# A change to a kernel

A Trainium2 kernel in raw Bass. Each change is traced through the code before it is run; then its result is given, and at the end why.

## The inputs

From the reference program:

~~~python
kernel_name = 'mk_pixart_seq_d2_seqx_r2_33bc91'
~~~

The reference program's inputs, by name, type and shape:

~~~text
x: float32 [8, 512, 512]
ctx_1024: float32 [8, 77, 512]
cond_1024: float32 [8, 512]
L0_xcond_Wq: float32 [512, 512]
L0_xcond_bq: float32 [512]
L0_xcond_Wkv: float32 [512, 1024]
L0_xcond_bkv: float32 [1024]
L0_xcond_Wp: float32 [512, 512]
L0_xcond_bp: float32 [512]
L0_xcond_Wss_q: float32 [512, 1024]
L0_xcond_bss_q: float32 [1024]
L0_xcond_Wss_kv: float32 [512, 1024]
L0_xcond_bss_kv: float32 [1024]
L1_xcond_W_mod: float32 [512, 3072]
L1_xcond_b_mod: float32 [3072]
L1_xcond_W_qkv: float32 [512, 1536]
L1_xcond_b_qkv: float32 [1536]
L1_xcond_W_proj: float32 [512, 512]
L1_xcond_b_proj: float32 [512]
L1_xcond_W_qc: float32 [512, 512]
L1_xcond_b_qc: float32 [512]
L1_xcond_W_kvc: float32 [512, 1024]
L1_xcond_b_kvc: float32 [1024]
L1_xcond_W_cproj: float32 [512, 512]
L1_xcond_b_cproj: float32 [512]
L1_xcond_W_mlp1: float32 [512, 2048]
L1_xcond_b_mlp1: float32 [2048]
L1_xcond_W_mlp2: float32 [2048, 512]
L1_xcond_b_mlp2: float32 [512]
~~~

## The kernel

This version passes the check below. Parts that the changes do not touch are left out, as marked.

~~~python
from contextlib import ExitStack
from dataclasses import dataclass
from concourse import mybir
F32 = mybir.dt.float32
F32R = mybir.dt.float32r
ALU = mybir.AluOpType
ACT = mybir.ActivationFunctionType
AX_X = mybir.AxisListType.X
P = 128
B, N, D = 8, 512, 512
S = 77
NH, HD = 16, 32
# ... lines 13 to 25 left out
SEQ = [(b, g) for b in range(B) for g in range(G)]
LAST = len(SEQ)
# ... lines 28 to 66 left out
        self.banks, self.free, self.given, self.of, self.before = list(banks), free, 0, {}, {}
# ... lines 68 to 70 left out
        before, self.free[bk], self.of[key] = self.free.get(bk), freed_at, bk
        self.before[key] = before
        return bk, before
def braid(*generators):
    left = [g for g in generators if g is not None]
    while left:
        for g in list(left):
            if next(g, StopIteration) is StopIteration:
                left.remove(g)
        if left:
            yield
def weave(*generators):
    for _ in braid(*generators):
        pass
def after(steps, generator):
    for _ in range(steps):
        yield
    yield from generator
# ... lines 89 to 101 left out
class Program:
# ... lines 103 to 145 left out
    def ring(self, *banks):
        return Turns(banks, self.banks_free)
# ... lines 148 to 153 left out
    def slots(self, name, ring, n, dmas=1):
        return SlotsDone([self.count(f"dma_{name}{i}", len(range(i, n, ring)), 16 * dmas) for i in range(ring)])
# ... lines 156 to 197 left out
class Norm:
    STEPS, HEAD = 1 + NT + 1 + NT + KC, 1 + NT + 1 + NT
    def __init__(self, k, source, source_ready, eps, mods, mods_ready, buffers, rings, first=1):
        self.k, self.source, self.source_ready, self.eps, self.mods, self.mods_ready = k, source, source_ready, eps, mods, mods_ready
# ... lines 202 to 207 left out
        self.wide = k.count("scalar_norm_float32", B * KC if mods else 0)
# ... lines 209 to 211 left out
    def ring(self, b):
        return self.rings[b >= self.first]
# ... lines 214 to 222 left out
    def vector(self, e, dve, b):
# ... lines 224 to 241 left out
        for c in range(KC):
            i = b * KC + c
            dve.wait_ge(*self.hi(i))
            wide = k.wides[k.wide_turns.of[self, i]][:] if self.mods else k.bank[:, self.ring(b).of[self, i], :]
            e.tensor_tensor(xl[:, c, :], wide, raw(xh[:, c, :]), ALU.subtract).then_inc(self.lo.sem, 1)
            yield
    def gpsimd(self, e, pool, b):
# ... lines 249 to 252 left out
        e.tensor_scalar(k.norm_rstd[:], k.norm_mean_var[:, :, 1], self.eps, None, ALU.add).then_inc(self.rstd.sem, 1)
# ... lines 254 to 257 left out
    def tensor(self, e, pe, b):
# ... lines 259 to 261 left out
        for c in range(KC):
            i = b * KC + c
            pe.wait_ge(*self.normed(b * NT + NT - 1))
            bk, before = self.ring(b).take((self, i), self.wide(i) if self.mods else self.lo(i))
# ... lines 266 to 271 left out
    def scalar(self, e, act, b, *parts_free):
# ... lines 273 to 278 left out
        if self.mods and b == 0:
            act.wait_ge(*self.mods_ready)
        for c in range(KC):
            i = b * KC + c
            bank = k.bank[:, self.ring(b).of[self, i], :]
            act.wait_ge(*self.turned(i))
            if self.mods:
                sc, sh = (MODS.index(m) for m in self.mods)
# ... lines 287 to 296 left out
def three_products(pairs):
    return [(l, r) for lh, ll, rh, rl in pairs for l, r in ((lh, rh), (lh, rl), (ll, rh))]
def product(e, out_ap, pairs, at_once=3):
    terms = three_products(pairs)
# ... lines 301 to 321 left out
class Prepare:
    def __init__(self, k, w):
# ... lines 324 to 347 left out
        self.results, self.chains = k.ring(0, 1, 2, 3), k.ring(6, 7)
# ... lines 349 to 398 left out
    def run(self, s, following):
# ... lines 400 to 403 left out
        def modulations(*sources):
            for i in sources:
                yield from s.modulation(i)
        s.begin()
        s.statistics()
        yield from braid(s.context(0), after(2, splits(1, 0, G)), after(2, modulations(0)))
        yield from braid(s.keys(0), splits(1, G, G), after(1, modulations(1)))
        yield from braid(s.values(0), modulations(2, 3), some(10, following))
        yield from braid(s.context(1), some(4, following))
        yield from braid(some(9, following), splits(0, 0, 2 * G))
        yield from s.keys(1)
        yield from s.values(1)
    def late(self, s):
        for i in range(EARLY, len(SOURCES)):
            yield from s.modulation(i)
        s.gates()
    def sync(self, e, sp):
# ... lines 421 to 449 left out
        def keys(j):
            yield from self.store_keys(e, sp, j) if j else idle(2 * G)()
        def values(j):
            yield from self.store_values(e, sp, j) if j else idle(TT)()
# ... lines 454 to 471 left out
    def gpsimd(self, e, pool):
# ... lines 473 to 498 left out
        def keys(j):
            yield from idle(2 * G)() if j else self.store_keys(e, pool, j)
        def values(j):
            yield from idle(TT)() if j else self.store_values(e, pool, j)
# ... lines 503 to 591 left out
    def tensor(self, e, pe):
# ... lines 593 to 603 left out
        def modulation(i):
            ring = self.mod_ring(i)
            bk, before = ring.take(("mod", i), self.mod_copied(i))
# ... lines 607 to 616 left out
            bk, before = ring.take(("mod turned", i), self.mod_made(i))
# ... lines 618 to 676 left out
        k = self.k
        def begin():
            act.wait_ge(*self.cond_loaded(0))
            e.activation(self.silu[:], self.cond[:], ACT.Exp, scale=-1.0).then_inc(self.exped.sem, 1)
            act.wait_ge(*self.bias_turned(0))
            e.copy(k.bias_cols[:], k.bank[:, self.chains.of["bias"], 0:N_BIAS]).then_inc(self.bias_copied.sem, 1)
        def modulation(i):
            act.wait_ge(*self.mod_product(i))
            if i >= 2:
                act.wait_ge(*self.mod_turned(i - 2))
            e.copy(self.mod_rows[i % 2][:], k.bank[:, self.mod_ring(i).of["mod", i], 0:P]).then_inc(self.mod_copied.sem, 1)
            for _ in range(3):
                yield
        def gates():
            act.wait_ge(*self.gates_turned(0))
            e.copy(self.gate_turned[:], k.bank[:, self.late_ring.of["gates"], 0:P]).then_inc(self.gates_copied.sem, 1)
        def context(j):
            for _ in range(1 + TT):
                yield
            xh, _ = self.parts
            if j:
                act.wait_ge(*self.mod_made(1))
                act.wait_ge(*self.vp(TT - 1))
            for c in range(KC):
                for w, (t0, t1) in enumerate(((0, FULL), (FULL, TT))):
                    i, n = 2 * (j * KC + c) + w, sum(self.rows(t) for t in range(t0, t1))
                    act.wait_ge(*self.turned(i))
                    if j:
                        act.wait_ge(*self.t_lo(KC - 1))
                    e.activation(self.xT[:, c, t0 * P:t0 * P + n], k.bank[:, self.results.of["context", i], 0:n],
                                 ACT.Copy).then_inc(self.t_wide.sem, 1)
                act.wait_ge(*self.t_wide(i))
                if j:
                    for b in range(B):
                        e.activation(self.xT[:, c, b * S:(b + 1) * S], self.xT[:, c, b * S:(b + 1) * S], ACT.Identity,
                                     bias=k.mod_col[:, 3, c, b:b + 1],
                                     scale=k.mod_col[:, 2, c, b:b + 1]).then_inc(self.modulated.sem, 1)
                    act.wait_ge(*self.modulated(c * B + B - 1))
                e.copy(xh[:, c, :], self.xT[:, c, :]).then_inc(self.t_hi.sem, 1)
                yield
        def keys(j):
            bcol = BIAS_AT[("L0_bkv", "L1_b_kvc")[1 - j]]
            act.wait_ge(*self.bias_copied(0))
            for w in range(2 * G):
                i, col = j * 2 * G + w, bcol + w // 2
                act.wait_ge(*self.kp(i))
                tile, before = self.key_slot(j, w)
                if before:
                    act.wait_ge(*before)
                e.activation(tile[:, 0, :], k.bank[:, self.results.of["key", i], 0:HALF], ACT.Identity,
                             bias=k.bias_cols[:, col:col + 1], scale=1.0).then_inc(self.k_hi.sem, 1)
                yield
        return PrepareSteps(begin, modulation, gates, lambda p: self.w.split_hi(e, act, p), context=context, keys=keys)
@dataclass
class ContextSteps:
    split: object = nothing
    load_keys: object = nothing
    load_diagonals: object = nothing
    load_values: object = nothing
    load_base: object = nothing
    add_base: object = nothing
    fetch: object = idle(1)
    turn: object = idle(Norm.STEPS)
    query: object = idle(4)
    maxima: object = idle(NT)
    max_rows: object = idle(1)
    attend: object = idle(GH)
    finish: object = idle(6)
    project: object = idle(4 * NT)
    values: object = nothing
class CrossAttention:
    LEAD, MAX, ROWS = 4, 3, 2
    HEADS_KEPT = 6
    def __init__(self, k, w, name, layer, tail, first_banks, first_turns, x_in, x_ready, x_out, eps, mods, mods_ready, wq, bq, wp, bp, at):
        self.k, self.w, self.name, self.layer, self.tail = k, w, name, layer, tail
        self.x_in, self.x_out, self.wq, self.bq, self.wp, self.bp, self.at = x_in, x_out, wq, bq, wp, bp, at
        self.products, self.first_products = k.ring(4, 5), k.ring(*first_banks)
        self.scores, self.max_banks, self.pairs = k.ring(0, 1), k.ring(2, 3), k.ring(6, 7)
        self.norm = Norm(k, x_in, x_ready, eps, mods, mods_ready, 1, (k.ring(*first_turns), self.pairs), 2)
        n, c = LAST, k.count
        self.bias_loaded = c("dma_projection_bias", 1, 16)
        self.key_ones, self.diagonal_zeros = c("vector_key_ones", 2), c("pool_diagonal_zeros", 2)
        self.k_loaded, self.v_loaded = k.slots("key_stack", 2, B, 3), k.slots("values", 2, B)
        self.d_loaded = k.slots("key_diagonals", 2, B, 2 * GH)
        self.q_product = c("tensor_queries", n)
        self.q_hi, self.q_lo = c("scalar_queries_hi", n), c("vector_queries_lo", n)
        self.q_stored, self.q_stacked = k.slots("query_store", 2, n), k.slots("query_stack", 4, n, 3)
        self.smax, self.negmax = c("tensor_scores_for_max", n * NT), c("vector_negated_maxima", n * NT)
        self.rows_turned = c("tensor_turned_maxima", n)
        self.row_hi, self.row_lo = c("scalar_max_row_hi", n), c("vector_max_row_lo", n)
        self.rows_put = k.slots("max_rows", 4, n, 2)
        self.score, self.exp = c("tensor_scores_by_key", n * GH), c("scalar_exponentials", n * GH)
        self.av, self.summed = c("tensor_value_sums", n), c("tensor_exponential_sums", n)
        self.heads_copied, self.heads_hi = c("scalar_heads_float32", n), c("scalar_heads_hi", n)
        self.sums_turned, self.inverted = c("vector_sums_turned", n), c("vector_reciprocals", n)
        self.spread, self.normalised = c("vector_reciprocals_spread", n), c("vector_normalised_heads", n)
        self.heads_lo = c("vector_heads_lo", n)
        self.x_loaded, self.x_stored = c("dma_x_rows", B, 16), c("dma_x_out", B, 16)
        self.based, self.projected = c("pool_residual_bases", B * NT), c("tensor_projections", B * NT)
        self.added = c("vector_residuals", B * NT)
        self.place()
    def place(self):
        k, at, name = self.k, self.at, self.name
        self.q = [k.at(f"{name}_query_stack{i}", [ST_MAX, GH, N], s_at(o), F32R) for i, o in enumerate(at["q"])]
        self.keys = [k.at(f"{name}_key_stack{i}", [ST_MAX, NH, S], o, F32R) for i, o in enumerate(at["keys"])]
        self.diagonals = [k.at(f"{name}_key_diagonals{i}", [P, G, 2, GH * S], o, F32R) for i, o in enumerate(at["diagonals"])]
        self.v = [k.at(f"{name}_values{i}", [S, D], s_at(at["v"] + 2 * i)) for i in range(2)]
        self.bias_tile = k.at(f"{name}_projection_bias", [P, D], OUTS + 8 * KB)
        self.p = k.at(f"{name}_exponentials", [S, self.HEADS_KEPT, N], s_at(at["p"]))
        self.w_q = k.pair(f"{name}_w_q", [P, KC, D], s_at(at["w_q"]), s_at(at["w_q"] + 8))
        self.w_p = k.pair(f"{name}_w_p", [P, KC, D], s_at(at["w_p"]), s_at(at["w_p"] + 8))
    def set_freed(self, parts, q, keys, diagonals, v, bias, p, o, wide, rows, x, context, negated=()):
        self.freed_parts, self.freed_q, self.freed_p, self.freed_v, self.freed_bias = parts, q, p, v, bias
        self.freed_keys, self.freed_diagonals = keys, diagonals
        self.freed_o, self.freed_wide, self.freed_rows, self.freed_negated, self.freed_x = o, wide, rows, negated, x
        self.context_stored = context
    def query_ring(self, n):
        return self.first_products if n < 2 else self.products
    def add_query_weights(self, *freed):
        self.wq_at = len(self.w.pieces)
        for m in range(G):
            self.w.columns(self.wq, m, self.w_q, m, *freed)
    def add_projection_weights(self, *freed):
        self.wp_at = len(self.w.pieces)
        for c in range(KC):
            self.w.chunk(self.wp, c, self.w_p, *freed)
    def run(self, s, following, beside=None):
        turning = {}
        def quarter(n):
            b, g = SEQ[n][0] + 1, SEQ[n][1]
            if b == B:
                return None
            if g == 0:
                turning[b] = s.turn(b)
                return after(1, some(1, turning[b]))
            if g == 1:
                return some(NT + 1, turning[b])
            if g == 2:
                return after(1, some(NT, turning[b]))
            return after(2, turning[b]) if g == 3 else None
        def splits():
            for m in range(G):
                s.split(self.wq_at + m)
                yield
        def base(b):
            s.load_base(b)
            yield
        yield from braid(s.turn(0), after(Norm.HEAD, splits()))
        for n in range(2):
            yield from braid(s.query(n), quarter(n))
        s.load_diagonals(0)
        weave(s.fetch(0))
        weave(s.fetch(1))
        yield from braid(s.query(2), s.maxima(0), quarter(2))
        yield from braid(s.query(3), s.maxima(1), s.max_rows(0), quarter(3))
        weave(s.fetch(2))
        s.load_keys(0)
        s.load_values(0)
        yield from braid(s.maxima(2), s.max_rows(1))
        s.load_diagonals(1)
        for n, (b, g) in enumerate(SEQ):
# ... lines 838 to 843 left out
            side = []
# ... lines 845 to 847 left out
            if g > 0 and b > 0:
                tiles = (0, 1, 2, 1)[g]
                part = after(4 if g == 1 else 0, some(tiles * 4, projecting))
                side += [part] * tiles
            if g == 0 and b > 0:
                side.append(after(1, base(b - 1)))
            if g == 0 and b > 0 and beside:
                side.append(after(1, some(3, beside)))
            m = n + self.LEAD
            asking = s.query(m) if m < LAST else None
            if asking and m % G == 0:
                asking = after(2, asking)
            if n >= LAST - G - 1:
                side.append(some((1, 4, 4, 4, 1)[n - LAST], following))
            yield from braid(s.attend(n), asking, asking if g >= 2 else None,
                             after(1, s.fetch(n + 3)) if n + 3 < LAST else None,
                             s.maxima(n + self.MAX) if n + self.MAX < LAST else None,
                             s.max_rows(n + self.ROWS) if n + self.ROWS < LAST else None,
                             s.finish(n - 1) if n else None, quarter(m) if m < LAST else None, *side)
            if g == 0 and b + 1 < B:
                s.load_values(b + 1)
        s.values(LAST - 1)
        s.load_base(B - 1)
        yield from s.finish(LAST - 1)
        yield from some(self.tail, following)
        s.add_base(B - 1)
        yield from s.project(B - 1)
    def sync(self, e, sp):
# ... lines 876 to 913 left out
        def load_base(b):
# ... lines 915 to 919 left out
            e.dma_start(k.x[:], self.x_in[b].rearrange("(t p) d -> p t d", p=P)).then_inc(self.x_loaded.sem, 16)
# ... lines 921 to 940 left out
        def max_rows(n):
            sp.wait_ge(*self.row_hi(n))
            sp.wait_ge(*self.row_lo(n))
            for w in range(2):
                e.dma_start(raw(self.q[n % 4][ST + w:ST + w + 1].rearrange("a h (t q) -> a (h t) q", q=P)),
                            raw(k.mr[n % 2][:, w, :])).then_inc(self.rows_put.sem(n), 16)
            yield
# ... lines 948 to 953 left out
        return ContextSteps(lambda p: self.w.stage(e, sp, p + Weights.AHEAD), load_keys, load_diagonals, load_values,
                            load_base, fetch=fetch, turn=lambda b: self.norm.sync(e, sp, b), query=query, max_rows=max_rows,
                            project=project)
    def gpsimd(self, e, pool):
# ... lines 958 to 968 left out
        return ContextSteps(load_diagonals=load_diagonals, add_base=add_base,
                            turn=lambda b: self.norm.gpsimd(e, pool, b))
    def vector(self, e, dve):
# ... lines 972 to 987 left out
        def maxima(n):
            if n >= 2:
                dve.wait_ge(*self.rows_turned(n - 2))
            else:
                for done in self.freed_negated:
                    dve.wait_ge(*done)
            for t in range(NT):
                i = n * NT + t
                bk = self.max_banks.of["max", i]
                dve.wait_ge(*self.smax(i))
                e.tensor_reduce(k.nm[n % 2][:, t:GH * NT:NT],
                                k.bank[:, bk, 0:GH * S].rearrange("p (h k) -> p h k", k=S),
                                AX_X, ALU.max, negate=True).then_inc(self.negmax.sem, 1)
                yield
        def max_rows(n):
            bk = self.max_banks.of["rows", n]
            dve.wait_ge(*self.row_hi(n))
            e.tensor_tensor(k.mr[n % 2][:, 1, :], k.bank[0:GH * NT, bk, 0:P], raw(k.mr[n % 2][:, 0, :]),
                            ALU.subtract).then_inc(self.row_lo.sem, 1)
            yield
        def finish(n):
            b, g = SEQ[n]
            yield
            dve.wait_ge(*self.summed(n))
            e.transpose(k.turned[:], k.bank[:, self.pairs.of["sums", n], :]).then_inc(self.sums_turned.sem, 1)
            yield
            dve.wait_ge(*self.sums_turned(n))
            e.reciprocal(k.inverse[:], k.turned[:, 0:N:HD]).then_inc(self.inverted.sem, 1)
            yield
            dve.wait_ge(*self.inverted(n))
            e.transpose(k.turned[:].rearrange("p (a b) -> p a b", b=HD),
                        k.inverse[:].unsqueeze(2).broadcast_to([P, N // HD, HD])).then_inc(self.spread.sem, 1)
            yield
            w = k.o_wide[n % 2]
            dve.wait_ge(*self.spread(n))
            dve.wait_ge(*self.heads_copied(n))
            e.tensor_tensor(w[:], w[:], k.turned[:], ALU.mult).then_inc(self.normalised.sem, 1)
            yield
            yield
            o = k.o[n % 6]
            dve.wait_ge(*self.heads_hi(n))
            e.tensor_tensor(o[:, 1, :], w[:], raw(o[:, 0, :]), ALU.subtract).then_inc(self.heads_lo.sem, 1)
        def project(b):
            for t in range(NT):
# ... lines 1032 to 1034 left out
                bk = self.products.of["project", i]
# ... lines 1036 to 1039 left out
        return ContextSteps(split=lambda p: self.w.split_lo(e, dve, p), load_keys=load_keys,
                            turn=lambda b: self.norm.vector(e, dve, b),
                            query=query, maxima=maxima, max_rows=max_rows, finish=finish, project=project)
    def tensor(self, e, pe):
        k = self.k
        (qh, ql), (ph, pl) = self.w_q, self.w_p
        def query(n):
            b, g = SEQ[n]
            xh, xl = self.norm.parts(b)
# ... lines 1049 to 1052 left out
            pe.wait_ge(*self.norm.ready(b))
            f = slice(g * P, (g + 1) * P)
            mm = yield from product(e, k.bank[:, bk, :], [(qh[:, c, f], ql[:, c, f], xh[:, c, :], xl[:, c, :]) for c in range(KC)])
            mm.then_inc(self.q_product.sem, 1)
            yield
        def maxima(n):
            b, g = SEQ[n]
            pe.wait_ge(*self.q_lo(n))
            pe.wait_ge(*self.d_loaded(b))
            out, diagonals = k.outs[n % 2], self.diagonals[b % 2]
            for t in range(NT):
                i, r = n * NT + t, slice(t * P, (t + 1) * P)
                bk, before = self.max_banks.take(("max", i), self.negmax(i))
                if before:
                    pe.wait_ge(*before)
                whole(product(e, k.bank[:, bk, 0:GH * S], [(out[:, 0, r], out[:, 1, r], diagonals[:, g, 0, :],
                                                            diagonals[:, g, 1, :])])).then_inc(self.smax.sem, 1)
                yield
        def max_rows(n):
            bk, before = self.max_banks.take(("rows", n), self.row_lo(n))
            if before:
                pe.wait_ge(*before)
            pe.wait_ge(*self.negmax(n * NT + NT - 1))
            e.transpose(k.bank[0:GH * NT, bk, 0:P], k.nm[n % 2][:], k.ident[:]).then_inc(self.rows_turned.sem, 1)
            yield
        def attend(n):
            b, g = SEQ[n]
            pe.wait_ge(*self.q_stacked(n))
            pe.wait_ge(*self.rows_put(n))
            pe.wait_ge(*self.k_loaded(b))
            pe.wait_ge(*self.key_ones(min(b, 1)))
            for h in range(GH):
                i = n * GH + h
                bk, before = self.scores.take(("score", i), self.exp(i))
                if before:
                    pe.wait_ge(*before)
                e.matmul(k.bank[0:S, bk, :], self.keys[b % 2][0:ST_MAX, g * GH + h, :], self.q[n % 4][0:ST_MAX, h, :],
                         start=True, stop=True).then_inc(self.score.sem, 1)
                yield
                if h == 0 and n > 0:
                    values(n - 1)
        def values(n):
            b, g = SEQ[n]
            bk, before = self.pairs.take(("heads", n), self.heads_copied(n))
# ... lines 1097 to 1104 left out
            bk, before = self.pairs.take(("sums", n), self.sums_turned(n))
# ... lines 1106 to 1111 left out
        def project(b):
            for t in range(NT):
# ... lines 1114 to 1116 left out
                bk, before = self.products.take(("project", i), self.added(i))
# ... lines 1118 to 1120 left out
                mm = yield from product(e, k.bank[:, bk, :], [(o[c][:, 0, r], o[c][:, 1, r], ph[:, c, :], pl[:, c, :]) for c in range(KC)])
                mm.then_inc(self.projected.sem, 1)
                yield
        return ContextSteps(turn=lambda b: self.norm.tensor(e, pe, b), query=query, maxima=maxima, max_rows=max_rows,
                            attend=attend, project=project, values=values)
    def scalar(self, e, act):
        k = self.k
        def turn(b):
            return self.norm.scalar(e, act, b, *((self.q_product(b * G - 1),) if b else self.freed_parts))
# ... lines 1130 to 1143 left out
        def max_rows(n):
            act.wait_ge(*self.rows_turned(n))
            if n >= 2:
                act.wait_ge(*self.rows_put(n - 2))
            else:
                for done in self.freed_rows:
                    act.wait_ge(*done)
            e.activation(k.mr[n % 2][:, 0, :], k.bank[0:GH * NT, self.max_banks.of["rows", n], 0:P],
                         ACT.Copy).then_inc(self.row_hi.sem, 1)
            yield
        def attend(n):
            for h in range(GH):
                i = n * GH + h
                if i >= self.HEADS_KEPT:
                    act.wait_ge(*self.summed((i - self.HEADS_KEPT) // GH))
                else:
                    for done in self.freed_p:
                        act.wait_ge(*done)
                act.wait_ge(*self.score(i))
                e.activation(self.p[:, i % self.HEADS_KEPT, :], k.bank[0:S, self.scores.of["score", i], :], ACT.Exp,
                             scale=SCALE).then_inc(self.exp.sem, 1)
                yield
        def finish(n):
            b, g = SEQ[n]
            yield
            act.wait_ge(*self.av(n))
            if n >= 2:
                act.wait_ge(*self.heads_lo(n - 2))
            else:
                for done in self.freed_wide:
                    act.wait_ge(*done)
            e.copy(k.o_wide[n % 2][:], k.bank[:, self.pairs.of["heads", n], :]).then_inc(self.heads_copied.sem, 1)
            for _ in range(4):
                yield
            act.wait_ge(*self.normalised(n))
            if n >= 6:
                act.wait_ge(*self.projected(((n - 6) // G) * NT + NT - 1))
            else:
                for done in self.freed_o:
                    act.wait_ge(*done)
            e.copy(k.o[n % 6][:, 0, :], k.o_wide[n % 2][:]).then_inc(self.heads_hi.sem, 1)
            yield
        return ContextSteps(split=lambda p: self.w.split_hi(e, act, p), turn=turn, query=query, max_rows=max_rows,
                            attend=attend, finish=finish)
@dataclass
class QkvSteps:
    begin: object = nothing
    split: object = nothing
    turn: object = idle(Norm.STEPS)
    product: object = nothing
    value: object = nothing
class Qkv:
    STEPS_AT = {0: 1, 2: 2, 3: 2, 4: 1, 5: 2, 6: 2, 7: 1}
    def __init__(self, k, w, x_in, x_ready, mods_ready):
        self.k, self.w = k, w
        self.proj, self.turns = k.ring(5, 0, 1), k.ring(6, 7)
        self.norm = Norm(k, x_in, x_ready, 1e-6, ("a_scale", "a_shift"), mods_ready, 2, (k.ring(2, 3), self.turns))
# ... lines 1201 to 1218 left out
    def run(self, s, following):
# ... lines 1220 to 1224 left out
        yield from braid(s.turn(0), after(Norm.HEAD, splits()))
# ... lines 1226 to 1245 left out
    def sync(self, e, sp):
# ... lines 1247 to 1261 left out
        return QkvSteps(begin, lambda p: self.w.stage(e, sp, p + Weights.AHEAD), lambda b: self.norm.sync(e, sp, b), product, value)
    def gpsimd(self, e, pool):
        return QkvSteps(turn=lambda b: self.norm.gpsimd(e, pool, b))
    def vector(self, e, dve):
# ... lines 1266 to 1283 left out
        return QkvSteps(split=lambda p: self.w.split_lo(e, dve, p), turn=lambda b: self.norm.vector(e, dve, b),
                        product=product, value=value)
    def tensor(self, e, pe):
        k = self.k
        def qk(b, m):
            i, f = b * 2 * G + m, slice((m % G) * P, (m % G + 1) * P)
            (wh, wl), (xh, xl) = self.w_qkv[m // G], self.norm.parts(b)
            pe.wait_ge(*self.norm.ready(b))
# ... lines 1292 to 1297 left out
        def value(b, t):
            i, r = b * NT + t, slice(t * P, (t + 1) * P)
            (wh, wl), (xh, xl) = self.w_qkv[2], self.norm.parts(b)
# ... lines 1301 to 1306 left out
        return QkvSteps(turn=lambda b: self.norm.tensor(e, pe, b), product=qk, value=value)
    def scalar(self, e, act):
        k = self.k
        def turn(b):
            return self.norm.scalar(e, act, b, *((self.v_product((b - 1) * NT - 1),) if b >= 2 else self.freed_parts[b]))
# ... lines 1312 to 1325 left out
class SelfSteps:
    split: object = nothing
    fetch: object = nothing
    load_values: object = nothing
    load_base: object = nothing
    add_base: object = nothing
    maxima: object = idle(GH * NT)
    max_rows: object = idle(1)
    attend: object = idle(GH * NT)
    finish: object = idle(15)
    project: object = idle(4 * NT)
    values: object = nothing
    sum_pair: object = nothing
class SelfAttention:
    FETCH, MAX, ROWS = 3, 2, 1
    def __init__(self, k, w, x_in, x_out, wp):
        self.k, self.w, self.x_in, self.x_out, self.wp = k, w, x_in, x_out, wp
        n, c = LAST, k.count
        self.key_ones = c("vector_self_key_ones", 4)
        self.q_fetched, self.k_fetched = k.slots("self_query_stack", 4, n, 3), k.slots("self_key_stack", 4, n, 3)
        self.v_loaded = k.slots("self_values", 3, n)
        self.smax, self.negmax = c("tensor_scores_for_max", n * GH * NT), c("vector_negated_maxima", n * GH * NT)
        self.rows_turned = c("tensor_turned_maxima", n)
        self.row_hi, self.row_lo = c("scalar_max_row_hi", n), c("vector_max_row_lo", n)
        self.rows_put = k.slots("self_max_rows", 4, n, 2)
        self.score, self.exp = c("tensor_scores_by_key", n * NT * GH), c("scalar_exponentials", n * NT * GH)
        self.av, self.summed = c("tensor_value_sums", n * NT), c("tensor_exponential_sums", n * 2)
        self.paired = c("pool_exponential_pairs", n * 2)
        self.heads_copied, self.heads_hi = c("scalar_heads_float32", n), c("scalar_heads_hi", n)
        self.sums_turned, self.inverted = c("vector_sums_turned", n), c("vector_reciprocals", n)
        self.spread, self.normalised = c("vector_reciprocals_spread", n), c("vector_normalised_heads", n)
        self.heads_lo = c("vector_heads_lo", n)
        self.x_loaded, self.x_stored = c("dma_x_rows", B, 16), c("dma_x_out", B, 16)
        self.gate_loaded = c("dma_self_gate", B, 32)
        self.based, self.projected = c("pool_residual_bases", B * NT), c("tensor_projections", B * NT)
        self.gated, self.added = c("vector_gated_rows", B * NT), c("pool_residuals", B * NT)
        self.scores, self.max_banks, self.products = k.ring(0, 1), k.ring(2, 3, 4), k.ring(5)
        self.heads, self.sums = k.ring(6), k.ring(7)
        self.q = [k.at(f"self_query_stack{i}", [ST_MAX, GH, N], s_at(at), F32R) for i, at in enumerate((0, 16, 80, 48))]
        self.keys = [k.at(f"self_key_stack{i}", [ST_MAX, GH, N], s_at(at + 8), F32R) for i, at in enumerate((0, 16, 80, 48))]
        self.p = [k.at(f"self_exponentials{i}", [P, GH, N], s_at(at)) for i, at in enumerate((32, 40, 64, 72))]
        self.w_p = k.pair("self_w_p", [P, KC, D], s_at(96), s_at(104))
        self.v = [k.at(f"self_values{i}", [P, NT, P], at) for i, at in enumerate((s_at(114), s_at(112), OUTS + 8 * KB))]
        self.gated_rows = k.at("self_gated_rows", [P, D], OUTS + 10 * KB)
        self.gate = k.at("self_gate_and_bias", [P, 2, D], WIDE)
    def add_weights(self, *freed):
        self.wp_at = len(self.w.pieces)
        for c in range(KC):
            self.w.chunk(self.wp, c, self.w_p, *freed)
    def set_freed(self, stack, p, v, gated, gate, gates_stored, qk_stored, v_stored, o, wide, rows, negated, x):
        self.freed_stack, self.freed_p, self.freed_v, self.freed_gated = stack, p, v, gated
        self.freed_gate, self.gates_stored, self.qk_stored, self.v_stored = gate, gates_stored, qk_stored, v_stored
        self.freed_o, self.freed_wide, self.freed_rows, self.freed_negated, self.freed_x = o, wide, rows, negated, x
    def run(self, s, following):
        for n in range(self.FETCH):
            s.fetch(n)
        s.load_values(0)
        yield
        yield from s.maxima(0)
        yield from braid(s.maxima(1), after(4, s.max_rows(0)))
        for n, (b, g) in enumerate(SEQ):
            if n < G:
                s.split(self.wp_at + n)
            if n + 1 < LAST:
                s.load_values(n + 1)
            if n + self.FETCH < LAST:
                s.fetch(n + self.FETCH)
            side = []
            if g == 1 and b > 0:
                s.add_base(b - 1)
                projecting = s.project(b - 1)
            if g > 0 and b > 0:
                tiles = (0, 1, 2, 1)[g]
                part = after(4 if g == 1 else 0, some(tiles * 4, projecting))
                side += [part] * tiles
            if n >= LAST - G - 1:
                side.append(some((1, 5, 3, 6, 8)[n - LAST], following))
            yield from braid(s.attend(n), s.maxima(n + self.MAX) if n + self.MAX < LAST else None,
                             after(2, s.max_rows(n + self.ROWS)) if n + self.ROWS < LAST else None,
                             s.finish(n - 1) if n else None, *side)
            if g == 0 and b > 0:
                s.load_base(b - 1)
        s.values(LAST - 1, NT - 1)
        s.sum_pair(LAST - 1, 1)
        s.load_base(B - 1)
        yield from s.finish(LAST - 1)
        yield from some(12, following)
        s.add_base(B - 1)
        yield from s.project(B - 1)
    def sync(self, e, sp):
        k = self.k
        def load_values(n):
            b, g = SEQ[n]
            if n >= 3:
                sp.wait_ge(*self.av((n - 3) * NT + NT - 1))
            else:
                for done in self.freed_v[n]:
                    sp.wait_ge(*done)
            for done in self.v_stored(b):
                sp.wait_ge(*done)
            e.dma_start(self.v[n % 3][:], k.v_self[b, :, g * P:(g + 1) * P].rearrange("(t p) d -> p t d", p=P)).then_inc(
                self.v_loaded.sem(n), 16)
        def load_base(b):
            if b > 0:
                sp.wait_ge(*self.x_stored(b - 1))
            else:
                for done in self.freed_x + self.freed_gate + self.gates_stored:
                    sp.wait_ge(*done)
            e.dma_start(k.x[:], self.x_in[b].rearrange("(t p) d -> p t d", p=P)).then_inc(self.x_loaded.sem, 16)
            for w in range(2):
                e.dma_start(self.gate[:, w, :], k.gate_rows[0, w, b].partition_broadcast(P)).then_inc(self.gate_loaded.sem, 16)
        def fetch(n):
            b, g = SEQ[n]
            if n >= 4:
                sp.wait_ge(*self.score(((n - 4) * NT + NT - 1) * GH + GH - 1))
            else:
                for done in self.freed_stack[n]:
                    sp.wait_ge(*done)
            for done in self.qk_stored(b, g):
                sp.wait_ge(*done)
            for r, s in enumerate((0, 1, 0)):
                e.dma_start(raw(self.q[n % 4][r * HD:(r + 1) * HD, :, :]), k.q_parts["self"][b, g, s].rearrange(
                    "(h p) t -> p h t", p=HD)).then_inc(self.q_fetched.sem(n), 16)
            for r, s in enumerate((0, 0, 1)):
                e.dma_start(raw(self.keys[n % 4][r * HD:(r + 1) * HD, :, :]), k.k_self[b, g, s].rearrange(
                    "(h p) t -> p h t", p=HD)).then_inc(self.k_fetched.sem(n), 16)
        def max_rows(n):
            sp.wait_ge(*self.row_hi(n))
            sp.wait_ge(*self.row_lo(n))
            for w in range(2):
                e.dma_start(raw(self.q[n % 4][ST + w:ST + w + 1].rearrange("a h (t q) -> a (h t) q", q=P)),
                            raw(k.mr[n % 2][:, w, :])).then_inc(self.rows_put.sem(n), 16)
            yield
        def project(b):
            for _ in range(4 * NT - 1):
                yield
            sp.wait_ge(*self.added(b * NT + NT - 1))
            e.dma_start(self.x_out[b].rearrange("(t p) d -> p t d", p=P), k.x[:]).then_inc(self.x_stored.sem, 16)
            yield
        return SelfSteps(lambda p: self.w.stage(e, sp, p + Weights.AHEAD), fetch, load_values, load_base,
                         max_rows=max_rows, project=project)
    def gpsimd(self, e, pool):
        k = self.k
        def add_base(b):
            pool.wait_ge(*self.x_loaded(b))
            pool.wait_ge(*self.gate_loaded(b))
            for t in range(NT):
                e.tensor_tensor(k.x[:, t, :], k.x[:, t, :], self.gate[:, 1, :], ALU.add).then_inc(self.based.sem, 1)
        def attend(n):
            for kt in range(NT):
                for h in range(GH):
                    yield
                    if h == 1:
                        if kt:
                            values(n, kt - 1)
                        elif n:
                            values(n - 1, NT - 1)
# ... lines 1483 to 1497 left out
        return SelfSteps(add_base=add_base, attend=attend, project=project, values=values)
    def vector(self, e, dve):
# ... lines 1500 to 1506 left out
        def maxima(n):
            if n >= 2:
                dve.wait_ge(*self.rows_turned(n - 2))
            else:
                for done in self.freed_negated:
                    dve.wait_ge(*done)
            for t in range(NT):
                for h in range(GH):
                    i = (n * NT + t) * GH + h
                    dve.wait_ge(*self.smax(i))
                    e.tensor_reduce(k.nm[n % 2][:, h * NT + t:h * NT + t + 1], k.bank[:, self.max_banks.of["max", i], :],
                                    AX_X, ALU.max, negate=True).then_inc(self.negmax.sem, 1)
                    yield
        def max_rows(n):
            dve.wait_ge(*self.row_hi(n))
            e.tensor_tensor(k.mr[n % 2][:, 1, :], k.bank[0:GH * NT, self.max_banks.of["rows", n], 0:P],
                            raw(k.mr[n % 2][:, 0, :]), ALU.subtract).then_inc(self.row_lo.sem, 1)
            yield
        def finish(n):
            for _ in range(10):
                yield
            dve.wait_ge(*self.summed(2 * n + 1))
            e.transpose(k.turned[:], k.bank[:, self.sums.of["sums", n], :]).then_inc(self.sums_turned.sem, 1)
            yield
            dve.wait_ge(*self.sums_turned(n))
            e.reciprocal(k.inverse[:], k.turned[:, 0:N:HD]).then_inc(self.inverted.sem, 1)
            yield
            dve.wait_ge(*self.inverted(n))
            e.transpose(k.turned[:].rearrange("p (a b) -> p a b", b=HD),
                        k.inverse[:].unsqueeze(2).broadcast_to([P, N // HD, HD])).then_inc(self.spread.sem, 1)
            yield
            w = k.o_wide[n % 2]
            dve.wait_ge(*self.spread(n))
            dve.wait_ge(*self.heads_copied(n))
            e.tensor_tensor(w[:], w[:], k.turned[:], ALU.mult).then_inc(self.normalised.sem, 1)
            yield
            yield
            o = k.o[n % 6]
            dve.wait_ge(*self.heads_hi(n))
            e.tensor_tensor(o[:, 1, :], w[:], raw(o[:, 0, :]), ALU.subtract).then_inc(self.heads_lo.sem, 1)
        def project(b):
            for t in range(NT):
# ... lines 1549 to 1558 left out
                e.tensor_tensor(self.gated_rows[:], k.bank[:, self.products.of["project", i], :], self.gate[:, 0, :],
                                ALU.mult).then_inc(self.gated.sem, 1)
                yield
        return SelfSteps(lambda p: self.w.split_lo(e, dve, p), fetch, maxima=maxima, max_rows=max_rows, finish=finish,
                         project=project)
    def tensor(self, e, pe):
        k = self.k
        ph, pl = self.w_p
        def maxima(n):
            pe.wait_ge(*self.q_fetched(n))
            pe.wait_ge(*self.k_fetched(n))
            for t in range(NT):
                for h in range(GH):
                    i = (n * NT + t) * GH + h
                    bk, before = self.max_banks.take(("max", i), self.negmax(i))
                    if before:
                        pe.wait_ge(*before)
                    e.matmul(k.bank[:, bk, :], self.q[n % 4][0:ST, h, t * P:(t + 1) * P], self.keys[n % 4][0:ST, h, :],
                             start=True, stop=True).then_inc(self.smax.sem, 1)
                    yield
        def max_rows(n):
            bk, before = self.max_banks.take(("rows", n), self.row_lo(n))
            if before:
                pe.wait_ge(*before)
            pe.wait_ge(*self.negmax(n * GH * NT + GH * NT - 1))
            e.transpose(k.bank[0:GH * NT, bk, 0:P], k.nm[n % 2][:], k.ident[:]).then_inc(self.rows_turned.sem, 1)
            yield
        def attend(n):
            pe.wait_ge(*self.rows_put(n))
            pe.wait_ge(*self.key_ones(min(n, 3)))
            for kt in range(NT):
                for h in range(GH):
                    i = (n * NT + kt) * GH + h
                    bk, before = self.scores.take(("score", i), self.exp(i))
                    if before:
                        pe.wait_ge(*before)
                    e.matmul(k.bank[:, bk, :], self.keys[n % 4][0:ST_MAX, h, kt * P:(kt + 1) * P],
                             self.q[n % 4][0:ST_MAX, h, :], start=True, stop=True).then_inc(self.score.sem, 1)
                    yield
                    if h == 1:
                        if kt:
                            values(n, kt - 1)
                        elif n:
                            values(n - 1, NT - 1)
# ... lines 1603 to 1629 left out
        def project(b):
            for t in range(NT):
# ... lines 1632 to 1634 left out
                bk, before = self.products.take(("project", i), self.gated(i))
# ... lines 1636 to 1638 left out
                mm = yield from product(e, k.bank[:, bk, :], [(o[c][:, 0, r], o[c][:, 1, r], ph[:, c, :], pl[:, c, :]) for c in range(KC)])
                mm.then_inc(self.projected.sem, 1)
                yield
        return SelfSteps(maxima=maxima, max_rows=max_rows, attend=attend, project=project, values=values, sum_pair=sum_pair)
    def scalar(self, e, act):
        k = self.k
        def max_rows(n):
            act.wait_ge(*self.rows_turned(n))
            if n >= 2:
                act.wait_ge(*self.rows_put(n - 2))
            else:
                for done in self.freed_rows:
                    act.wait_ge(*done)
            e.activation(k.mr[n % 2][:, 0, :], k.bank[0:GH * NT, self.max_banks.of["rows", n], 0:P],
                         ACT.Copy).then_inc(self.row_hi.sem, 1)
            yield
        def attend(n):
            for kt in range(NT):
                if n > 0:
                    act.wait_ge(*self.paired(2 * (n - 1) + kt // 2))
                    act.wait_ge(*(self.av((n - 1) * NT + kt) if kt % 2 else self.summed(2 * (n - 1) + kt // 2)))
                else:
                    for done in self.freed_p[kt // 2]:
                        act.wait_ge(*done)
                for h in range(GH):
                    i = (n * NT + kt) * GH + h
                    act.wait_ge(*self.score(i))
                    e.activation(self.p[kt][:, h, :], k.bank[:, self.scores.of["score", i], :], ACT.Exp,
                                 scale=SCALE).then_inc(self.exp.sem, 1)
                    yield
        def finish(n):
            yield
            yield
            act.wait_ge(*self.av(n * NT + NT - 1))
            if n >= 2:
                act.wait_ge(*self.heads_lo(n - 2))
            else:
                for done in self.freed_wide:
                    act.wait_ge(*done)
            e.copy(k.o_wide[n % 2][:], k.bank[:, self.heads.of["heads", n], :]).then_inc(self.heads_copied.sem, 1)
            for _ in range(12):
                yield
            act.wait_ge(*self.normalised(n))
            if n >= 6:
                act.wait_ge(*self.projected(((n - 6) // G) * NT + NT - 1))
            else:
                for done in self.freed_o:
                    act.wait_ge(*done)
            e.copy(k.o[n % 6][:, 0, :], k.o_wide[n % 2][:]).then_inc(self.heads_hi.sem, 1)
            yield
        return SelfSteps(lambda p: self.w.split_hi(e, act, p), max_rows=max_rows, attend=attend, finish=finish)
@dataclass
class MlpSteps:
    split: object = nothing
    turn: object = idle(Norm.STEPS)
# ... lines 1694 to 1698 left out
class Mlp:
    LAG = 3
    UP_AHEAD = 3
    def __init__(self, k, w, x_in, x_ready, mods_ready, w_up, w_down):
        self.k, self.w, self.x_in, self.w_up, self.w_down = k, w, x_in, w_up, w_down
        self.banks, self.acc = k.ring(0, 1, 2, 3), k.ring(4, 5, 6, 7)
        self.norm = Norm(k, x_in, x_ready, 1e-6, ("m_scale", "m_shift"), mods_ready, 2, (k.ring(2, 3), self.banks))
# ... lines 1706 to 1717 left out
        self.norm.parts = lambda b: self.parts[b % 2]
# ... lines 1719 to 1738 left out
    def run(self, s):
# ... lines 1740 to 1744 left out
        yield from braid(s.turn(0), after(Norm.HEAD, splits()))
# ... lines 1746 to 1769 left out
    def sync(self, e, sp):
        k = self.k
        def load(b):
# ... lines 1773 to 1777 left out
            e.dma_start(k.x[:], self.x_in[b].rearrange("(t p) d -> p t d", p=P)).then_inc(self.x_loaded.sem, 16)
# ... lines 1779 to 1783 left out
        return MlpSteps(lambda p: self.w.stage(e, sp, p + Weights.AHEAD), lambda b: self.norm.sync(e, sp, b), load,
                        residual=residual)
    def gpsimd(self, e, pool):
# ... lines 1787 to 1792 left out
        return MlpSteps(turn=lambda b: self.norm.gpsimd(e, pool, b), add_base=add_base)
    def vector(self, e, dve):
# ... lines 1795 to 1811 left out
        return MlpSteps(lambda p: self.w.split_lo(e, dve, p), lambda b: self.norm.vector(e, dve, b), up=up, residual=residual)
    def tensor(self, e, pe):
        k = self.k
        def up(b, j):
            i = b * JC + j
            (uh, ul), (xh, xl) = self.up_w[j], self.norm.parts(b)
            pe.wait_ge(*self.norm.ready(b))
# ... lines 1819 to 1840 left out
        return MlpSteps(turn=lambda b: self.norm.tensor(e, pe, b), up=up, down=down)
    def scalar(self, e, act):
        k = self.k
        def turn(b):
            if b == 0:
                k.wide_turns.free.update(enumerate(self.freed_wides))
            return self.norm.scalar(e, act, b, *((self.up((b - 1) * JC - 1),) if b >= 2 else self.freed_parts[b]))
# ... lines 1848 to 1876 left out
class Whole:
    PIECES = 4 * G + 2 * (G + KC) + 3 * G + KC + 2 * JC
    def __init__(self, k):
        self.k, a = k, k.a
        w = Weights(k, self.PIECES)
        last, tiles = LAST - 1, B * NT - 1
# ... lines 1883 to 1895 left out
        prepare.late_ring = l0.pairs
# ... lines 1897 to 1929 left out
        attention.set_freed(
# ... lines 1931 to 1933 left out
            gate=(qkv.norm.ready(B - 1),), gates_stored=(prepare.gates_out(3),),
# ... lines 1935 to 1938 left out
        third_freed = (attention.added(tiles), attention.av(LAST * NT - 1))
# ... lines 1940 to 1946 left out
        mlp.set_freed(parts=((cross.q_product(last),), (cross.projected(tiles),)), x=(cross.x_stored(B - 1),),
                      gt=(attention.av(LAST * NT - 1),), wides=(attention.added(tiles),) * 2,
# ... lines 1949 to 1993 left out
def kernel(**inputs):
    import numpy as _np
    import concourse.bacc as _bacc
    from concourse import mybir as _mybir
    from concourse.bass_utils import run_bass_kernel_spmd as _run
# ... lines 1999 to 2008 left out
~~~

## The check

Each version is built for the chip and then run in the instruction-level simulator with its race detector on. The run must end, and the outputs must be finite and agree with the reference within bounds. A version can fail by a data race, a semaphore race, a deadlock, NaN or inf, wrong values, a read of memory that it has not written, or a refusal by the build. The simulator fills memory that was never written with NaN and refuses most reads of bytes that still belong to an earlier tile. The race detector takes semaphore waits and drains, with what follows from them, as order. Queue order serves between TensorE's matmuls and transposes, except in the row-tile case below; on another engine it does not order a compute instruction's write after an earlier compute instruction's read, whatever the distance. It also counts as data races, when nothing orders them, two engines on one PSUM bank and 32-partition quadrant, reads included; two matmuls from different row tiles of one tiling mode into one bank and quadrant; and two Pool instructions in which different Q7 cores both read or both write the same 16 partitions, the cores being counted from each operand's start partition. A wait on an engine's compute instruction covers its earlier compute instructions. Most reads of SBUF or PSUM bytes last written under another tensor's name are refused, padding included.

## Change 1, to the kernel above

~~~diff
--- before.py
+++ after.py
@@ -752,7 +752,7 @@
         self.x_in, self.x_out, self.wq, self.bq, self.wp, self.bp, self.at = x_in, x_out, wq, bq, wp, bp, at
         self.products, self.first_products = k.ring(4, 5), k.ring(*first_banks)
         self.scores, self.max_banks, self.pairs = k.ring(0, 1), k.ring(2, 3), k.ring(6, 7)
-        self.norm = Norm(k, x_in, x_ready, eps, mods, mods_ready, 1, (k.ring(*first_turns), self.pairs), 2)
+        self.norm = Norm(k, x_in, x_ready, eps, mods, mods_ready, 1, (k.ring(*first_turns), self.products), 2)
         n, c = LAST, k.count
         self.bias_loaded = c("dma_projection_bias", 1, 16)
         self.key_ones, self.diagonal_zeros = c("vector_key_ones", 2), c("pool_diagonal_zeros", 2)
~~~

### Trace

1. The diff has one hunk, in `CrossAttention.__init__`. The second ring given to `Norm` changes from `self.pairs` (banks 6, 7) to `self.products` (banks 4, 5). `Norm.ring(b)` is `self.rings[b >= self.first]` with first = 2, so only the turns of batches 2 to 7 move. No shape, SBUF byte or semaphore count changes. The ring object is shared with `query` for n >= 2 and with `project`.

2. Sizes: D = 512, P = 128 and N = 512 give NT = KC = 4. With 16 heads of 32, G = GH = 4 and LAST = 32. `Norm.HEAD` is 10 and `STEPS` is 14, so the last four steps of a turn are one bank take each, c = 0..3.

3. Could the new owners collide on a bank? `Turns` objects share `banks_free`, and the printed tail of `take` returns `before = self.free.get(bk)` and stores the new `freed_at`. Every taker on PE waits on the previous owner's release, so B is not indicated. The keys `(self, i)`, `("project", i)` and the query's key can coexist. A consumer finds the bank through `self.ring(b).of[self, i]`, the same object, so the lookup also follows. The rotation itself is in omitted lines; with two banks, uses in turn (name `Turns`, counter `given`) alternate.

4. Is a release ever awaited before its owner has finished on PE? A transpose taken and issued in one step cannot cause that. A product stays open: `mm = yield from product(...)` with 4 pairs has 12 terms, three at a time. `query` defaults to `idle(4)` and `project` to `idle(4 * NT)`, so each takes four steps. The take is in step 1, and the last matmuls with `then_inc` are in step 4.

5. Batch 0, n = 3 (g = 3): m = 7. `asking` is listed twice, so query(7) takes X in round 1 and ends in round 2. `quarter(7)` is `after(2, turning[2])`: c = 0 takes Y in round 3, c = 1 takes X in round 4. X needs the query's release, whose matmuls are already issued. Scalar's turn waits for `q_product(7)`, also issued. There is no project while b = 0, so this visit closes.

6. Which steps of the turn fall in the g = 3 quarter? g = 0 runs 1, g = 1 runs `NT + 1` = 5, g = 2 runs `NT` = 4: ten, exactly HEAD. The g = 3 quarter is therefore the four takes, beginning in round 3 after two idle rounds.

7. Batch 1, n = 7, SEQ[7] = (1, 3): m = 11, and `quarter(11)` finishes turn(3), which uses the moved ring. Project(0) has done one tile at g = 1 and two at g = 2 (`(0, 1, 2, 1)[g]`), so its tile 3 runs here as `some(4, projecting)`, once per round. The `braid` order is attend, asking, asking, fetch, maxima, max_rows, finish, quarter, side.

8. PE by rounds:
   - Round 1: query(11) takes X and runs two steps. The side then starts project tile i = 3, taking Y with freed_at `self.added(3)`.
   - Round 2: query(11) ends; project step 2.
   - Round 3: turn c = 0 takes X and waits for the finished query's release; project step 3.
   - Round 4: turn c = 1 takes Y. `before` is `added(3)`, and PE waits. Project step 4, with `mm.then_inc(self.projected.sem, 1)`, stands behind this wait because side follows quarter.

9. Can `added(3)` arrive otherwise? It counts `vector_residuals`, produced by DVE from the project bank after the projection completes. `projected(3)` needs the last three matmuls behind PE's own wait. The Trainium skill (TensorE page) says MATMULs start and complete in program order; only LDWEIGHTS is pulled ahead. Nothing can break the cycle.

10. Does the result depend on which bank is X? No: four consecutive takes are query, project, c = 0, c = 1, so the second and fourth coincide at either parity. The bodies of `some`, `product` and `take` are omitted; the step counts rest on the printed idle constants.

11. Freed banks 6 and 7 retain heads and sums and, in L0, the late modulations and gates; fewer owners there adds no unfinished product.

12. Weighing: bank ownership remains ordered, so a race or wrong value is not the first event. PE waiting at n = 7 for a release that depends on its own later matmuls is certain on every schedule. The forecast is a hang.

Verdict before the run: it deadlocks (chance of passing: 5 in 100).

### Result

The version deadlocked.

~~~text
DeadlockException: Deadlock detected!
simulate(): machine quiescent with 48 timeline(s) still parked — deadlock:
  core 0 I-1398: parked on SemWait { wait: SyncWait { sync_type: semaphore, id: 203, ant_name: Some("vector_residuals"), wait_mode: sem_ge_imm, wait_value: Some(4), wait_reg: None }, receive_overhead_ns: 29 }
  core 0 I-14374: parked on SemWait { wait: SyncWait { sync_type: semaphore, id: 157, ant_name: Some("tensor_turned_rows"), wait_mode: sem_ge_imm, wait_value: Some(14), wait_reg: Non
~~~

## Trying a fix

Steps 8 and 9 found this fault. `vector_residuals` at 4 is `added(3)`, and `tensor_turned_rows` at 14 is `turned(13)`, batch 3, c = 1: 3 * 4 + 1. The message is cut there. One repair is to issue `projected(3)` before that take.

~~~diff
--- before.py
+++ after.py
@@ -814,5 +814,5 @@
             if g == 2:
                 return after(1, some(NT, turning[b]))
-            return after(2, turning[b]) if g == 3 else None
+            return after(3 if b > 1 else 2, turning[b]) if g == 3 else None
         def splits():
             for m in range(G):
~~~

For batches 2 to 7 the four takes move to rounds 4 to 7. In round 4, c = 0 meets the finished query's bank; project tile 3 ends in that round, so c = 1 in round 5 waits on work already issued on PE and likely on DVE. Batch 1 keeps its timing, so the prologue's step count, which `following` relies on, stays. The loop's longer braid precedes n = 27. The omitted step bodies are the main risk. Chance of passing: 87 in 100.

The patched version passed the check.

The pass confirms that delaying the four takes by one round, for batches 2 to 7, removes the hang. The patch cures the fault and keeps the turns on banks 4 and 5. That DVE finishes tile 3 in round 4 rests on left-out lines. Another place to mend would be the order of `quarter` and `*side` in `braid`; no run tested that. The patched version was not run on a chip.

## Why change 1 failed

The deciding rule comes from the code: an engine's stream cannot pass a wait whose increment depends on its own later instruction. Before the change the turns of batches 2 and later shared `self.pairs` with heads and sums, released by `heads_copied` and `sums_turned`, not by an unfinished projection. The Trainium skill (Debugging Trainium Hangs) names an unsatisfiable set of semaphore waits as a usual cause of a hang, so a chip would hang too (not run).

The trace in hindsight. The forecast was right, and steps 8 and 9 decided it. Step 3's rotation and step 4's "three at a time" rest on left-out bodies; step 10 admits this in part. The parked values support the schedule, and so does the patched version, which passes once c = 1 comes a round after the projection's last step. Step 5's claim that the visit at n = 3 closes is supported too, since the parked wait is the one found for n = 7.

To carry over. When a user of PSUM banks moves to another ring, list the takes in emission order and check whether an owner whose product is spread over several steps is still unfinished when its bank is taken again on the same engine.
